# Graph layer: mean of edge and source messages, residual, layer norm

A Trainium2 kernel in raw Bass, and a series of changes to it. Each change is traced through the code, then its result is given.

The kernel runs five engine streams ordered only by semaphores, over `ROUNDS` rounds of up to twelve 1,024-edge chunks in five segments. For each chunk SP loads edge rows, DVE builds a one-hot of the destinations, PE multiplies the two into a `chunk_ps` bank, and DVE adds the bank into a window of `sums`. A chunks also gather their source rows. For the remaining groups DVE makes keys, PE transposes them through `turn_ps`, ACT spreads them, PE counts destination and source pairs in `count_ps`, and ACT moves the counts out; PE applies them to `x_parts` into `x_ps`, which `add_group` adds. After the rounds come a guarded fallback path, the weight products, the mean, the residual and the normalization.

## The inputs

The reference program's inputs, by name, type and shape:

~~~text
x: float32 [6250, 128]
src: int32 [206250]
dst: int32 [206250]
edge_attr_128: float32 [206250, 128]
L0_gnn_W_node: float32 [128, 128]
L0_gnn_b_node: float32 [128]
L0_gnn_W_edge: float32 [128, 128]
L0_gnn_b_edge: float32 [128]
L0_gnn_W_msg: float32 [128, 128]
L0_gnn_b_msg: float32 [128]
~~~

## The kernel

This version passes the check below. Parts that the changes do not touch are left out, as marked.

~~~python
from contextlib import ExitStack
import concourse.bass as bass
from concourse import mybir
ALU = mybir.AluOpType
ACT = mybir.ActivationFunctionType
AX = mybir.AxisListType
F32 = mybir.dt.float32
BF16 = mybir.dt.bfloat16
I32 = mybir.dt.int32
P = 128
D = 128
EPS = 1e-5
CH = 1024
J = CH // P
W = 64
WN = 2
WE = 125
NB = 250
PB = NB // WN
BATCH = 25
SEGS = PB // BATCH
FILL = 5
FILLS = BATCH // FILL
HOT_CUTS = (0, 3, FILLS)
ROW = 550
A_ROUND, B_ROUND = 4, 8
SEG_CHUNKS = [[("A", 0), ("B", 0), ("B", 1)], [("A", 1), ("B", 2), ("B", 3)], [("A", 2), ("B", 4), ("B", 5)],
              [("A", 3), ("B", 6)], [("B", 7)]]
PER_ROUND = A_ROUND + B_ROUND
EDGE_SLOTS = 4
SPLIT_B = (1, 3, 5, 6, 7)
PART_SLOTS = 2
ONEHOT_SLOTS = 3
GATHER_SLOTS = 2
CHUNK_BANKS = 2
M_BANKS = 4
SPAN = 5
ACT_SHARE = 2
SPLIT_BLOCKS = 7
def gnn_layer(nc, x, src, dst, edge_attr, w_node, b_node, w_edge, b_edge, w_msg, b_msg, out):
    N = x.shape[0]
    E = edge_attr.shape[0]
    NFULL = E // CH
    OWN = NFULL * CH
    REPEATED = CH - (E - OWN)
    NCH = NFULL + 1
    GROUPS = N // NB
    SPANS = GROUPS // SPAN
    ROUNDS = (2 * GROUPS + 1) // 3
    G0 = GROUPS - ROUNDS
    CA = A_ROUND * ROUNDS
    LAST_B = NCH - CA - B_ROUND * (ROUNDS - 1)
    PAIRS = (ROUNDS - 3) // 2
    XB = -(-N // P)
    KEYS = WN * XB
    KPAD = -(-KEYS // 4) * 4
    WINDOWS = -(-N // W)
    NP = WINDOWS * W
    NROW = E // ROW
    T1 = NCH - P
    assert N % NB == 0 and NB % WN == 0 and FILL * KEYS <= 512
# ... lines 62 to 65 left out
    with ExitStack() as ctx:
        def sb(name, shape, dt=F32):
            return ctx.enter_context(nc.sbuf_tensor(name, shape, dt))
        def psum(name):
            return ctx.enter_context(nc.psum_tensor(name, [P, 512], F32))
        def sem(name):
            return ctx.enter_context(nc.semaphore(name))
        sums = sb("sums", [P, 2, NP])
        x_parts = sb("x_parts", [P, 3, XB, D], BF16)
        COUNTS = XB * NB
# ... lines 76 to 78 left out
        HALF = COUNTS // 2
# ... lines 80 to 82 left out
        def early(n, dt=F32):
            at = place[0]
            place[0] += n
            assert place[0] <= HALF
            return region[:, at:at + n].bitcast(dt) if dt != F32 else region[:, at:at + n]
# ... lines 88 to 161 left out
        fb_rel = sb("fb_rel", [P, J])[:, :]
        fb_pos = sb("fb_pos", [P, J])[:, :]
        fb_node = win_dst[1][:, 0:WN * GROUPS].bitcast(F32)
        chunk_ps = [psum(f"chunk_ps{k}") for k in range(CHUNK_BANKS)]
        count_ps = [psum(f"count_ps{k}") for k in range(M_BANKS)]
        x_ps = psum("x_ps")
        turn_ps = psum("turn_ps")
        firsts_in = sem("firsts_in")
        dst_in = sem("dst_in")
        src_first_in = sem("src_first_in")
        src_in = sem("src_in")
        x_raw_in = sem("x_raw_in")
        small_in = sem("small_in")
# ... lines 175 to 265 left out
        out_pairs = out.rearrange("(g p h) d -> g p h d", p=PB, h=WN)
        def at_least(eng, s, n):
            if not isinstance(n, int) or n > 0:
                eng.wait_ge(s, n)
        def in_turn(eng, count, step):
            step(0, 0, 0, False)
            step(1, 0, 1, False)
            with eng.Fori(0, (count - 3) // 2) as i:
                step(i * 2 + 2, i + 1, 0, False)
                step(i * 2 + 3, i + 1, 1, False)
            step(count - 1, (count - 1) // 2, 0, True)
        def chunks_of(last):
            segs, pos = [], 0
            for seg in SEG_CHUNKS:
                mine = []
                for kind, n in seg:
                    if kind == "A" or not last or n < LAST_B:
                        mine.append((kind, n, pos))
                        pos += 1
                segs.append(mine)
            return segs
        def chunk_id(m, kind, n):
            return m * A_ROUND + n if kind == "A" else m * B_ROUND + n + CA
        def after(m, last, pos, ahead):
            flat = [c for seg in chunks_of(last) for c in seg]
            if pos + ahead < len(flat):
                kind, n, _ = flat[pos + ahead]
                return m, kind, n
            if last:
                return None
            kind, n, _ = [c for seg in chunks_of(False) for c in seg][pos + ahead - len(flat)]
            return m + 1, kind, n
        SPLIT_POS = [pos for seg in chunks_of(False) for kind, n, pos in seg if kind == "B" and n in SPLIT_B]
        def is_split(kind, n):
            return kind == "B" and n in SPLIT_B
        def halves(words):
            both = words.bitcast(BF16).rearrange("p j (d h) -> p j d h", h=2)
            return both[:, :, :, 0], both[:, :, :, 1]
        def onehot_bf(slot):
            return onehot[:, slot, 0:J // 2, :].rearrange("p j w -> p (j w)").bitcast(BF16).rearrange("p (j w) -> p j w", j=J)
        A_POS = [pos for seg in chunks_of(False) for kind, n, pos in seg if kind == "A"]
        BLOCK_CUTS = [XB * s // SEGS for s in range(SEGS + 1)]
        def rows_before(half, odd):
            return half * 3 + (4 if odd else 2)
        block = ctx.enter_context(nc.Block())
        @block.sync
        def _(sp):
# ... lines 313 to 325 left out
            for w, a in enumerate((w_node, w_edge, w_msg)):
                sp.dma_start(weights[:, w, :], a).then_inc(small_in, 16)
            for w, a in enumerate((b_node, b_edge)):
                sp.dma_start(bias_col[:, w:w + 1], a.rearrange("(d a) -> d a", a=1)).then_inc(small_in, 16)
            sp.dma_start(bias_m[:, :], b_msg.rearrange("(a d) -> a d", a=1)).then_inc(small_in, 16)
            def load(m, half, odd, last):
                for seg in chunks_of(last):
                    for kind, n, pos in seg:
                        t = m * PER_ROUND + pos
                        k = pos % EDGE_SLOTS
                        at_least(sp, chunk_done, t - EDGE_SLOTS + 1)
                        final = last and kind == "B" and n == LAST_B - 1
                        sp.dma_start(edges[:, k, :, :], edge_last if final else edge_rows[chunk_id(m, kind, n)]).then_inc(edge_in[k], 16)
                        if isinstance(m, int) and m == 0 and pos == 1:
                            sp.dma_start(src_col[:, A_ROUND:CA, :], src[A_ROUND * CH:CA * CH].rearrange("(c p j) -> p c j", p=P, j=J)).then_inc(src_in, 16)
                            sp.wait_ge(x_zeroed, 1)
                            whole = N // P
                            sp.dma_start(x_raw[:, 0:whole * D].rearrange("p (b d) -> p b d", d=D), x[0:whole * P, :].rearrange("(b p) d -> p b d", p=P)).then_inc(x_raw_in, 16)
                            sp.dma_start(x_raw[0:N - whole * P, whole * D:XB * D], x[whole * P:N, :]).then_inc(x_raw_in, 16)
            in_turn(sp, ROUNDS, load)
            sp.wait_ge(x_mm, ROUNDS - 1)
# ... lines 347 to 352 left out
                def fb_load(c, edge_part, dst_part, src_part):
                    sp.wait_ge(fb_chunk_done, c + 1)
                    sp.dma_start(edges[:, 0, :, :], edge_part).then_inc(fb_edge_in, 16)
                    sp.dma_start(fb_dst_int, dst_part.rearrange("a (p j) -> p (a j)", j=J)).then_inc(fb_col_in, 16)
                    sp.dma_start(fb_src_int, src_part.rearrange("a (p j) -> p (a j)", j=J)).then_inc(fb_col_in, 16)
                    sp.dma_start(fb_row_int, dst_part.to_broadcast([PB, CH])).then_inc(fb_row_in, 16)
# ... lines 359 to 371 left out
        def _(pool):
            pool.iota(iota_bf[:, :], pattern=[[1, P]], base=0, channel_multiplier=0, allow_small_or_imprecise_dtypes=True).then_inc(consts, 1)
            pool.iota(iota_we[:, :], pattern=[[1, P]], base=0, channel_multiplier=0, allow_small_or_imprecise_dtypes=True).then_inc(consts, 1)
            pool.iota(iota_p[:, :], pattern=[[0, 1]], base=0, channel_multiplier=1, allow_small_or_imprecise_dtypes=True).then_inc(consts, 1)
            pool.iota(penalty, pattern=[[1, CH]], base=0, channel_multiplier=0, allow_small_or_imprecise_dtypes=True).then_inc(consts, 1)
            pool.iota(window_node[:, :], pattern=[[NB, GROUPS + 1]], base=0, channel_multiplier=WN, allow_small_or_imprecise_dtypes=True).then_inc(consts, 1)
            def pass_waits():
                pool.sem_inc(passed, 1)
            def gather(slot, columns, copied, copied_value, done):
                pool.tensor_copy(src_idx[:, slot, :], columns).then_inc(copied, 1)
                pool.wait_ge(copied, copied_value)
                pass_waits()
                for j in range(J):
                    pool.indirect_dma_start(out=gathered[:, slot, j, :], out_offset=None, in_=x[:, :],
                                            in_offset=bass.IndirectOffsetOnAxis(ap=src_idx[:, slot, j:j + 1], axis=0)).then_inc(done, 16)
            def gather_chunk(m, n):
# ... lines 388 to 393 left out
                gather(slot, src_col[:, bass.ds(m * A_ROUND + n, 1), :].rearrange("p a j -> p (a j)"), idx_copied,
                       m * A_ROUND + n + 1, x_in[slot])
            def search_row(job, group):
                at_least(pool, row_counted, job)
                pass_waits()
                pool.tensor_copy(row_idx[:, :], row_start_int[:, bass.ds(group, 1)]).then_inc(row_idx_set, 1)
                pool.wait_ge(row_idx_set, job + 1)
                pass_waits()
                pool.indirect_dma_start(out=rows[:, :], out_offset=None, in_=dst.rearrange("(r e) -> r e", e=ROW),
                                        in_offset=bass.IndirectOffsetOnAxis(ap=row_idx[:, 0:1], axis=1)).then_inc(row_in, 16)
            def load_windows(kind, number, arrays):
                pool.wait_ge(start_ready[kind], number + 1)
                pass_waits()
                for to, array in arrays:
                    pool.indirect_dma_start(out=to[:, :], out_offset=None, in_=array.rearrange("(r e) -> r e", e=WE),
                                            in_offset=bass.IndirectOffsetOnAxis(ap=start_int[kind][:, 0:1], axis=1)).then_inc(win_in[kind], 16)
# ... lines 410 to 434 left out
            def add_bias(made, done):
                with pool.Fori(0, SPANS) as s:
                    shape = [PB, SPAN * WN, D]
                    pool.wait_ge(done, s + 1)
                    pool.tensor_tensor(bias_rows, has_edge[:, bass.ds(s * (SPAN * WN), SPAN * WN)].rearrange("p (k a) -> p k a", a=1).to_broadcast(shape),
                                       bias_row[:, :].rearrange("p (a d) -> p a d", a=1).to_broadcast(shape), ALU.mult).then_inc(made, 1)
                    pool.wait_ge(made, s + 1)
                    span = resid[:, bass.ds(s * (SPAN * WN), SPAN * WN), :]
# ... lines 443 to 460 left out
        @block.tensor
        def _(pe):
            pe.wait_ge(firsts_ready, 1)
            pe.matmul(count_ps[2][:, 0:NROW], ones[0:1, :], scratch[0:1, :], start=True, stop=True).then_inc(firsts_spread, 1)
            pe.wait_ge(small_in, 96)
            pe.wait_ge(ident_ready, 2)
            pe.transpose(turn_ps[:, 0:D], weights[:, 2, :], ident[:, :]).then_inc(wm_turned, 1)
            pe.wait_ge(rel_nat_ready, 1)
            for t, n in ((0, P), (1, T1)):
                turned = count_ps[t][:, :].bitcast(BF16).rearrange("p (j c) -> p j c", j=J)
                for j in range(J):
                    mm = pe.transpose(turned[:, j, 0:n], rel_nat[0:n, t, j:CH:J], ident_bf[0:n, 0:n])
            mm.then_inc(rel_turned, 1)
            pe.wait_ge(wm_ready, 1)
            for k in range(2):
                pe.matmul(turn_ps[:, k * D:(k + 1) * D], weights[:, k, :], wm_t[:, :], start=True, stop=True)
            pe.matmul(turn_ps[0:PB, 2 * D:3 * D], bias_rep[:, 0:PB], wm_t[:, :], start=True, stop=False)
            pe.matmul(turn_ps[0:PB, 2 * D:3 * D], ones[0:1, 0:PB], bias_m[:, :], start=False, stop=True).then_inc(weights_mm, 1)
            def chunk_matmuls(bank, kinds, hot):
                for kind, rows_of in kinds:
                    for j in range(J):
                        mm = pe.matmul(bank[:, kind * W:(kind + 1) * W], rows_of[:, j, :], hot[:, j, :], start=(j == 0), stop=(j == J - 1))
                return mm
            def chunk(m, kind, n, pos):
                t = m * PER_ROUND + pos
                k = pos % EDGE_SLOTS
                pe.wait_ge(onehot_ready, t + 1)
                at_least(pe, chunk_added, t - CHUNK_BANKS + 1)
                pe.wait_ge(edge_in[k], (m * (PER_ROUND // EDGE_SLOTS) + (pos // EDGE_SLOTS + 1)) * 16)
                if is_split(kind, n):
                    part_slot = SPLIT_B.index(n) % PART_SLOTS
                    pe.wait_ge(split_ready, m * len(SPLIT_B) + (SPLIT_B.index(n) + 1))
                    lower, upper = halves(edge_rest[:, part_slot, :, :])
                    parts = (halves(edges[:, k, :, :])[1], upper, lower)
                    for p, part in enumerate(parts):
                        for j in range(J):
                            mm = pe.matmul(chunk_ps[pos % CHUNK_BANKS][:, W:2 * W], part[:, j, :], onehot_bf(pos % ONEHOT_SLOTS)[:, j, :],
                                           start=(p == 0 and j == 0), stop=(p == len(parts) - 1 and j == J - 1))
                    mm.then_inc(chunk_done, 1)
                    return
                kinds = [(1, edges[:, k, :, :])]
                if kind == "A":
                    slot = n % GATHER_SLOTS
                    pe.wait_ge(x_in[slot], (m * (A_ROUND // GATHER_SLOTS) + (n // GATHER_SLOTS + 1)) * (16 * J))
                    kinds.append((0, gathered[:, slot, :, :]))
                chunk_matmuls(chunk_ps[pos % CHUNK_BANKS], kinds, onehot[:, pos % ONEHOT_SLOTS, :, :]).then_inc(chunk_done, 1)
            pe.wait_ge(prologue_done, 1)
            def turn_keys(m):
                pe.wait_ge(keys_ready, m + 1)
                at_least(pe, keys_spread, m)
                turned = turn_ps[:, :].bitcast(BF16)
                pe.transpose(turned[0:WE, 0:PB], row_bf[:, :], ident_bf[0:PB, 0:PB])
                pe.transpose(turned[0:WE, P:P + PB], key_bf[:, :], ident_bf[0:PB, 0:PB]).then_inc(keys_turned, 1)
            def count_batch(m, s):
                for f in range(FILLS):
                    if f in HOT_CUTS:
                        pe.wait_ge(hots_ready, m * (2 * SEGS) + (2 * s + HOT_CUTS.index(f) + 1))
                    fill = s * FILLS + f
                    bank = fill % M_BANKS
                    if fill >= M_BANKS:
                        pe.wait_ge(bank_moved, m * (SEGS * FILLS) + (fill - M_BANKS + 1))
                    else:
                        before = max(q for q in range(SEGS * FILLS) if q % M_BANKS == bank)
                        at_least(pe, bank_moved, (m - 1) * (SEGS * FILLS) + (before + 1))
                    for w in range(FILL):
                        win = f * FILL + w
                        mm = pe.matmul(count_ps[bank][:, w * KEYS:(w + 1) * KEYS], row_hot[0:WE, win, :], key_hot[0:WE, win, 0:KEYS],
                                       start=True, stop=True)
                    mm.then_inc(bank_filled, 1)
            def apply_x(g, odd, s):
                if s == 0:
                    pe.wait_ge(bank_moved, (g + 1) * (SEGS * FILLS))
                    at_least(pe, x_added, g)
                for b in range(BLOCK_CUTS[s], BLOCK_CUTS[s + 1]):
                    for part in range(3):
                        mm = pe.matmul(x_ps[:, 0:NB], x_parts[:, part, b, :], counts[odd][:, b, :],
                                       start=(b == 0 and part == 0), stop=(b == XB - 1 and part == 2))
                if s == SEGS - 1:
                    mm.then_inc(x_mm, 1)
            def step(m, half, odd, last):
                first = isinstance(m, int) and m == 0
                for s, seg in enumerate(chunks_of(last)):
                    for kind, n, pos in seg:
                        chunk(m, kind, n, pos)
                        if first and pos == CHUNK_BANKS - 1:
                            turn_keys(0)
                    count_batch(m, s)
                    if isinstance(m, int) and m == 1 and s == 0:
                        pe.wait_ge(x_lo, XB // SPLIT_BLOCKS)
                    if not first:
                        apply_x(m - 1, 1 - odd, s)
                    if s == 2 and not last:
                        turn_keys(m + 1)
            in_turn(pe, ROUNDS, step)
            pe.wait_ge(caps_ready, 1)
            sums_of = chunk_ps[0]
            pe.wait_ge(chunk_added, NCH)
            pe.matmul(sums_of[0:1, 0:2], ones[:, 0:1], captured[:, 0:2], start=True, stop=True)
            pe.matmul(sums_of[0:1, 2:3], ones[0:CA, 0:1], captured[0:CA, 0:1], start=True, stop=True)
            pe.matmul(sums_of[0:1, 3:3 + ROUNDS], ones[0:PB, 0:1], captured[0:PB, 2:2 + ROUNDS], start=True, stop=True)
            pe.matmul(sums_of[0:1, 64:64 + WN * GROUPS], ones[0:PB, 0:1], degree[:, :], start=True, stop=True).then_inc(caps_summed, 1)
            for s in range(SEGS):
                apply_x(ROUNDS - 1, 0, s)
            pe.wait_ge(flag_ready, 1)
            flag = pe.value_load(flag_int[0:1, 0:1], min_val=0, max_val=1)
            with pe.If(flag > 0):
                with pe.Fori(0, NCH) as c:
                    with pe.Fori(0, WINDOWS) as w:
                        pe.wait_ge(fb_edge_in, (c + 1) * 16)
                        pe.wait_ge(fb_x_in, (c + 1) * (16 * J))
                        pe.wait_ge(fb_onehot, c * WINDOWS + w + 1)
                        chunk_matmuls(chunk_ps[0], [(1, edges[:, 0, :, :]), (0, gathered[:, 0, :, :])], onehot[:, 0, :, :]).then_inc(fb_mm, 1)
            def apply_weights(g, i):
                if i != 1:
                    pe.wait_ge(applied_moved, g + 1 if i == 0 else g)
                for k in range(2):
                    mm = pe.matmul(count_ps[i % 2][:, 0:NB], w_both[:, k, :], sums[:, k, bass.ds(g * NB, NB)], start=(k == 0), stop=(k == 1))
                mm.then_inc(applied_mm, 1)
            def turn_applied(g, i):
                pe.wait_ge(applied_moved, g + 2)
                if i != 1:
                    pe.wait_ge(resid_ready, (g + 1 if i == 0 else g) * WN)
                for h in range(WN):
                    mm = pe.transpose(count_ps[2 + i % 2][0:PB, h * D:(h + 1) * D], applied[i % 2][:, h:NB:WN], ident[:, :])
                mm.then_inc(applied_turned, 1)
# ... lines 586 to 593 left out
        def _(dve):
            steps = [0]
            def link(ins):
                steps[0] += 1
                ins.then_inc(dve_chain, 1)
                dve.wait_ge(dve_chain, steps[0])
# ... lines 600 to 603 left out
            dve.wait_ge(consts, 5)
            dve.tensor_scalar(node_half[:, :], window_node[:, :], -0.5, None, ALU.add).then_inc(half_ready, 1)
            dve.tensor_scalar(ident[:, :], iota_we[:, :], iota_p[:, 0:1], None, ALU.is_equal).then_inc(ident_ready, 1)
            dve.tensor_scalar(ident_bf[:, :], iota_we[:, :], iota_p[:, 0:1], None, ALU.is_equal).then_inc(ident_ready, 1)
            dve.wait_ge(firsts_in, 48)
            dve.tensor_copy(scratch[0:1, :], firsts_int[:, :]).then_inc(firsts_ready, 1)
# ... lines 610 to 618 left out
            def row_starts(g0, g1):
                at = row_start[:, g0:g1]
                link(dve.tensor_scalar(at, row_count[:, g0:g1], float(ROW) / 2, float(NROW) * ROW / 2 - ROW, ALU.mult, ALU.add))
                link(dve.tensor_scalar(at, at, 0.0, float(E - ROW), ALU.max, ALU.min))
                link(dve.tensor_copy(row_start_int[:, g0:g1], at))
                link(dve.tensor_scalar(row_middle[:, g0:g1], at, float(ROW // 2), None, ALU.add))
                dve.sem_inc(offsets_ready, 1)
            dve.wait_ge(rows_before_ready, 2)
            row_starts(G0, G0 + 2)
            dve.wait_ge(small_in, 96)
            dve.wait_ge(wm_turned, 1)
            dve.tensor_copy(wm_t[:, :], turn_ps[:, 0:D])
            link(dve.tensor_scalar(bias_rep[:, :], ones[:, :], bias_col[:, 0:1], bias_col[:, 1:2], ALU.mult, ALU.add))
            dve.sem_inc(wm_ready, 1)
            dve.wait_ge(rel_turned, 1)
            for t, n in ((0, P), (1, T1)):
                turned = count_ps[t][:, :].bitcast(BF16).rearrange("p (j c) -> p c j", j=J)
                link(dve.tensor_copy(rel_col[:, t * P:t * P + n, :], turned[:, 0:n, :]))
            dve.wait_ge(weights_mm, 1)
            dve.tensor_copy(w_both[:, :, :], turn_ps[:, 0:2 * D].rearrange("p (k d) -> p k d", k=2))
            link(dve.tensor_copy(bias_row[:, :], turn_ps[0:PB, 2 * D:3 * D]))
            dve.sem_inc(prologue_done, 1)
            def count_captured():
                inside = penalty.bitcast(BF16)[:, 0:CH]
                for t, n in ((0, P), (1, T1)):
                    link(dve.tensor_scalar(inside[0:n, :], rel_nat[0:n, t, :], 0.0, None, ALU.is_ge))
                    link(dve.scalar_tensor_tensor(inside[0:n, :], rel_nat[0:n, t, :], float(W), inside[0:n, :], ALU.is_lt, ALU.mult,
                                                  accum_out=captured[0:n, t:t + 1]))
            def find_start(job, kind, group):
                dve.wait_ge(row_counted, job + 1)
                dve.scalar_tensor_tensor(start_tmp[:, :], sign_sum[:, :], 0.5, row_middle[:, bass.ds(group, 1)], ALU.mult, ALU.add).then_inc(start_step, 1)
                dve.wait_ge(start_step, job * 2 + 1)
                dve.tensor_scalar(start[kind][:, :], start_tmp[:, :], float(E - WE), 0.0, ALU.min, ALU.max).then_inc(start_step, 1)
                dve.wait_ge(start_step, job * 2 + 2)
                dve.tensor_copy(start_int[kind][:, :], start[kind][:, :]).then_inc(start_ready[kind], 1)
            def count_degree(kind, group, unit):
                for h in range(WN):
                    dve.tensor_scalar(held[:, h, :], rel_key[:, :], float(unit * h), None, ALU.is_equal, ALU.add,
                                      accum_out=degree[:, bass.ds(group * WN + h, 1)]).then_inc(degree_step, 1)
            def make_keys(m, jobs):
                group = m + G0
                dve.wait_ge(win_in[0], (m + 1) * 32)
                at_least(dve, keys_turned, m)
                dve.tensor_scalar(src_block[:, :], win_src[:, :], 7, None, ALU.logical_shift_right).then_inc(key_step, 1)
                dve.tensor_scalar(src_row[:, :], win_src[:, :], P - 1, None, ALU.bitwise_and).then_inc(key_step, 1)
                at_least(dve, degree_step, jobs * WN)
                dve.tensor_scalar(rel_key[:, :], win_dst[0][:, :], window_node[:, bass.ds(group, 1)], float(XB), ALU.subtract, ALU.mult).then_inc(key_step, 1)
                dve.tensor_scalar(early_edge[:, :], iota_we[0:PB, 0:WE], start[0][:, 0:1], float(CA * CH), ALU.add, ALU.is_lt).then_inc(key_step, 1)
                dve.wait_ge(key_step, m * 6 + 4)
                dve.tensor_tensor(key[:, :], rel_key[:, :], src_block[:, :], ALU.add).then_inc(key_step, 1)
                dve.tensor_copy(row_bf[:, :], src_row[:, :]).then_inc(key_step, 1)
                dve.wait_ge(key_step, m * 6 + 6)
                dve.scalar_tensor_tensor(key_bf[:, :], early_edge[:, :], 1024.0, key[:, :], ALU.mult, ALU.add).then_inc(keys_ready, 1)
                count_degree(0, group, XB)
                dve.wait_ge(degree_step, jobs * WN + WN)
                dve.wait_ge(keys_ready, m + 1)
                dve.tensor_scalar(held[:, WN, :], key_bf[:, :], 0.0, None, ALU.is_ge).then_inc(keys_used, 1)
                dve.wait_ge(keys_used, m * 2 + 1)
                dve.scalar_tensor_tensor(held[:, WN, :], key_bf[:, :], float(KEYS), held[:, WN, :], ALU.is_lt, ALU.mult,
                                         accum_out=captured[0:PB, bass.ds(m + 2, 1)]).then_inc(keys_used, 1)
                dve.wait_ge(keys_used, m * 2 + 2)
            def only_degrees(k, jobs):
                dve.wait_ge(win_in[1], (k + 1) * 16)
                at_least(dve, degree_step, jobs * WN)
                dve.tensor_scalar(rel_key[:, :], win_dst[1][:, :], window_node[:, bass.ds(k, 1)], None, ALU.subtract).then_inc(only_step, 1)
                dve.wait_ge(only_step, k + 1)
                count_degree(1, k, 1)
            def degrees_before(half, odd):
                return half * 3 + (3 if odd else 1)
            def make_hots(m, odd, s):
                if s == 0:
                    dve.wait_ge(keys_spread, m + 1)
                for f0, f1 in zip(HOT_CUTS, HOT_CUTS[1:]):
                    at_least(dve, bank_filled, m * (SEGS * FILLS) + ((s - 1) * FILLS + f1))
# ... lines 693 to 700 left out
            def make_onehot(m, kind, n, pos):
                t = m * PER_ROUND + pos
                at_least(dve, chunk_done, t - ONEHOT_SLOTS + 1)
                rel = rel_col[:, bass.ds(chunk_id(m, kind, n), 1), :]
                to = onehot_bf(pos % ONEHOT_SLOTS) if is_split(kind, n) else onehot[:, pos % ONEHOT_SLOTS, :, :]
                dve.tensor_tensor(to, iota_bf[:, 0:W].rearrange("p (a w) -> p a w", a=1).to_broadcast([P, J, W]),
                                  rel.rearrange("p a j -> p j a").to_broadcast([P, J, W]), ALU.is_equal).then_inc(onehot_ready, 1)
            def split_edges(m, n, pos):
# ... lines 709 to 714 left out
                at_least(dve, chunk_done, before)
                dve.wait_ge(edge_in[k], (m * (PER_ROUND // EDGE_SLOTS) + (pos // EDGE_SLOTS + 1)) * 16)
                rest = edge_rest[:, part_slot, :, :]
                lower, upper = halves(rest)
                dve.tensor_tensor(rest, edges[:, k, :, :], halves(edges[:, k, :, :])[1], ALU.subtract).then_inc(split_step, 1)
                dve.wait_ge(split_step, m * len(SPLIT_B) + (index + 1))
                dve.tensor_tensor(lower, rest, upper, ALU.subtract).then_inc(split_ready, 1)
            def add_chunk(m, kind, n, pos, groups_added):
                t = m * PER_ROUND + pos
                at = dve.value_load(base_int[0:1, bass.ds(chunk_id(m, kind, n), 1)], min_val=0, max_val=NP - W)
                at_least(dve, chunk_added, t)
                at_least(dve, x_added, groups_added)
                dve.wait_ge(chunk_done, t + 1)
                k0, kn = (0, 2) if kind == "A" else (1, 1)
                to = sums[:, k0:2, bass.ds(at, W)]
                dve.tensor_tensor(to, to, chunk_ps[pos % CHUNK_BANKS][:, k0 * W:2 * W].rearrange("p (k w) -> p k w", k=kn), ALU.add).then_inc(chunk_added, 1)
            def add_group(g, chunks):
                at_least(dve, chunk_added, chunks)
                dve.wait_ge(x_mm, g + 1)
                to = sums[:, 0, bass.ds((g + G0) * NB, NB)]
                dve.tensor_tensor(to, to, x_ps[:, 0:NB], ALU.add).then_inc(x_added, 1)
            def split_rest(to, part, seen, signal):
                wide = SPLIT_BLOCKS * D
                for k in range(XB // SPLIT_BLOCKS):
                    dve.wait_ge(seen, k + 1)
                    dve.tensor_tensor(to(k), x_raw[:, k * wide:(k + 1) * wide],
                                      x_parts[:, part, k * SPLIT_BLOCKS:(k + 1) * SPLIT_BLOCKS, :].rearrange("p b d -> p (b d)"),
                                      ALU.subtract).then_inc(signal, 1)
            def step(m, half, odd, last):
                first = isinstance(m, int) and m == 0
                second = isinstance(m, int) and m == 1
                groups_added = m - 1 if not (first or second) else 0
                for s, seg in enumerate(chunks_of(last)):
                    if s == 0 and not first and not second:
                        add_group(m - 2, m * PER_ROUND - 1)
                    for kind, n, pos in seg:
                        if pos > 0:
                            back = [c for sg in chunks_of(last) for c in sg][pos - 1]
                            add_chunk(m, back[0], back[1], back[2], groups_added)
                        elif not first:
                            back = [c for sg in chunks_of(False) for c in sg][-1]
                            add_chunk(m - 1, back[0], back[1], back[2], groups_added)
                        ahead = after(m, last, pos, ONEHOT_SLOTS - 1)
# ... lines 758 to 766 left out
                    elif not last:
                        make_hots(m + 1, 1 - odd, 0)
                    if s == 0 and odd:
                        only_degrees(half, degrees_before(half, 1) - 1)
                    if s == 1 and not last:
                        make_keys(m + 1, degrees_before(half, odd))
                    if s == 2 and not odd and not last:
                        find_start(rows_before(half, 0), 1, half)
                    if s == 3 and not last:
                        find_start(rows_before(half, odd) + (0 if odd else 1), 0, m + (G0 + 2))
                    if first and s == 0:
                        split_rest(lambda k: x_raw[:, k * SPLIT_BLOCKS * D:(k + 1) * SPLIT_BLOCKS * D], 0, x_hi, x_rest)
                    if first and s == 2:
                        split_rest(lambda k: x_parts[:, 2, k * SPLIT_BLOCKS:(k + 1) * SPLIT_BLOCKS, :].rearrange("p b d -> p (b d)"), 1, x_mid, x_lo)
            make_onehot(0, "A", 0, 0)
            make_onehot(0, "B", 0, 1)
            link(dve.memset(sums[:, 1, :], 0.0))
            find_start(0, 0, G0)
            count_captured()
            make_keys(0, 0)
            find_start(1, 0, G0 + 1)
            dve.wait_ge(rows_before_ready, GROUPS + 1)
            row_starts(0, G0)
            row_starts(G0 + 2, GROUPS + 1)
            make_hots(0, 0, 0)
            dve.wait_ge(sums_zeroed, 1)
            in_turn(dve, ROUNDS, step)
# ... lines 794 to 804 left out
            dve.tensor_copy(flag_int[:, :], totals[:, 3:4]).then_inc(flag_ready, 1)
            dve.tensor_scalar(has_edge[:, :], degree[:, :], 1.0, None, ALU.min).then_inc(has_edge_ready, 1)
            add_group(ROUNDS - 2, NCH)
            dve.wait_ge(x_added, ROUNDS - 1)
            add_group(ROUNDS - 1, NCH)
            dve.wait_ge(flag_ready, 1)
            dve.wait_ge(x_added, ROUNDS)
            flag = dve.value_load(flag_int[0:1, 0:1], min_val=0, max_val=1)
            with dve.If(flag > 0):
# ... lines 814 to 818 left out
                def fb_chunk(c, last):
                    dve.wait_ge(fb_col_in, (c + 1) * 32)
                    dve.tensor_copy(fb_rel, fb_dst_int).then_inc(fb_moved, 1)
                    if last:
                        dve.wait_ge(fb_moved, c * (WINDOWS + 1) + 1)
                        dve.tensor_scalar(fb_pos, iota_p[:, 0:1].to_broadcast([P, J]), float(J), None, ALU.mult).then_inc(fb_chain, 1)
                        dve.wait_ge(fb_chain, 3)
                        dve.tensor_tensor(fb_pos, fb_pos, iota_we[:, 0:J], ALU.add).then_inc(fb_chain, 1)
# ... lines 827 to 831 left out
                    with dve.Fori(0, WINDOWS) as w:
# ... lines 833 to 836 left out
                        dve.wait_ge(fb_onehot, n + 1)
                        dve.tensor_scalar(fb_rel, fb_rel, -float(W), None, ALU.add).then_inc(fb_moved, 1)
                        dve.wait_ge(fb_mm, n + 1)
                        to = sums[:, :, bass.ds(w * W, W)]
                        dve.tensor_tensor(to, to, chunk_ps[0][:, 0:2 * W].rearrange("p (k w) -> p k w", k=2), ALU.add).then_inc(fb_added, 1)
                        dve.wait_ge(fb_added, n + 1)
                    e0 = REPEATED if last else 0
# ... lines 844 to 868 left out
            def add_message(g, i):
                dve.wait_ge(applied_turned, g + 2)
                for h in range(WN):
                    k = g * WN + h
                    row = resid[:, bass.ds(k, 1), :].rearrange("p a d -> p (a d)")
                    dve.scalar_tensor_tensor(row, count_ps[2 + i % 2][0:PB, h * D:(h + 1) * D], recip[:, bass.ds(k, 1)], row, ALU.mult, ALU.add).then_inc(resid_ready, 1)
            def take_stats(g):
                dve.wait_ge(resid_ready, (g + 2) * WN)
                for h in range(WN):
                    k = g * WN + h
                    dve.bn_stats(stats[:, bass.ds(k, 1), :].rearrange("p a s -> p (a s)"),
                                 resid[:, bass.ds(k, 1), :].rearrange("p a d -> p (a d)")).then_inc(stats_done, 1)
            def columns(of, s):
                return of[:, bass.ds(s * (SPAN * WN), SPAN * WN)]
# ... lines 883 to 897 left out
            def make_scale(s):
                dve.wait_ge(std_ready, s + 1)
                dve.reciprocal(columns(rstd, s), columns(stddev, s)).then_inc(rstd_ready, 1)
                dve.wait_ge(rstd_ready, s + 1)
                dve.scalar_tensor_tensor(columns(shift, s), columns(mean, s), -1.0, columns(rstd, s), ALU.mult, ALU.mult).then_inc(shift_ready, 1)
            def span_stats(s, first):
                dve.wait_ge(resid_biased, s + 2)
                for i in range(SPAN):
# ... lines 906 to 920 left out
        def _(act):
            def round_part(part, seen, signal):
                wide = SPLIT_BLOCKS * D
                for k in range(XB // SPLIT_BLOCKS):
                    if seen is not None:
                        act.wait_ge(seen, k + 1)
                    act.copy(x_parts[:, part, k * SPLIT_BLOCKS:(k + 1) * SPLIT_BLOCKS, :].rearrange("p b d -> p (b d)"),
                             x_raw[:, k * wide:(k + 1) * wide]).then_inc(signal, 1)
            def count_row(job, group):
                act.wait_ge(row_in, (job + 1) * 16)
                at_least(act, start_step, job * 2)
                act.activation(row_signs[:, :], rows[:, :], ACT.Sign, bias=node_half[:, bass.ds(group, 1)], scale=-1.0,
                               accum_out=sign_sum[:, :]).then_inc(row_counted, 1)
            def spread_keys(m, odd):
                act.wait_ge(keys_turned, m + 1)
                turned = turn_ps[:, :].bitcast(BF16)
                at_least(act, bank_filled, (m - 1) * (SEGS * FILLS))
                for four, at in ((row4, 0), (key4, P)):
                    ins = act.copy(four[0:WE, odd, :, :], turned[0:WE, at:at + PB].rearrange("p (w a) -> p w a", a=1).to_broadcast([WE, PB, 4]))
                ins.then_inc(keys_spread, 1)
            def move_bank(m, odd, fill):
                act.wait_ge(bank_filled, m * (SEGS * FILLS) + (fill + 1))
                act.copy(counts[odd][:, :, fill * FILL * WN:(fill + 1) * FILL * WN],
                         count_ps[fill % M_BANKS][:, 0:FILL * KEYS].rearrange("p (n b) -> p b n", b=XB)).then_inc(bank_moved, 1)
            def step(m, half, odd, last):
                first = isinstance(m, int) and m == 0
                for s in range(SEGS):
                    if s == 0:
                        at_least(act, x_mm, m - 1)
                    if s == 1 and first:
                        round_part(1, x_rest, x_mid)
                    if s == 0 and isinstance(m, int) and m == 1:
                        act.wait_ge(x_lo, XB // SPLIT_BLOCKS)
                    if s == 2 and not odd and not last:
                        count_row(rows_before(half, 0), half)
                    if s == 3 and not last:
                        spread_keys(m + 1, 1 - odd)
# ... lines 958 to 960 left out
            def count_samples(groups, before):
                for k, g in enumerate(groups):
                    at_least(act, rows_before_ready, before + k)
                    act.activation(row_signs[:, 0:NROW], firsts[0:PB, :], ACT.Sign, bias=node_half[:, g:g + 1], scale=-1.0,
                                   accum_out=row_count[:, g:g + 1]).then_inc(rows_before_ready, 1)
# ... lines 966 to 974 left out
            count_row(0, G0)
            act.wait_ge(row_counted, 1)
            count_samples(others[len(others) // 2:], 2 + len(others) // 2)
            act.wait_ge(rows_before_ready, GROUPS + 1)
            count_row(1, G0 + 1)
            spread_keys(0, 0)
            act.wait_ge(x_raw_in, 32)
            round_part(0, None, x_hi)
            act.wait_ge(prologue_done, 1)
            in_turn(act, ROUNDS, step)
            def move_applied(s, i):
                g = s * SPAN + i
                act.wait_ge(applied_mm, g + 1)
                if i != 1:
                    act.wait_ge(applied_turned, g + 1 if i == 0 else g)
                act.copy(applied[i % 2], count_ps[i % 2][:, 0:NB]).then_inc(applied_moved, 1)
            def take_roots(s):
                act.wait_ge(var_ready, s + 1)
                cols = bass.ds(s * (SPAN * WN), SPAN * WN)
                act.activation(stddev[:, cols], var_eps[:, cols], ACT.Sqrt).then_inc(std_ready, 1)
            def normalize(s, i0, i1):
                act.wait_ge(shift_ready, s + 1)
                for i in range(i0, i1):
                    k = s * (SPAN * WN) + i
                    row = resid[:, bass.ds(k, 1), :].rearrange("p a d -> p (a d)")
                    act.activation(row, row, ACT.Identity, bias=shift[:, bass.ds(k, 1)], scale=rstd[:, bass.ds(k, 1)]).then_inc(y_ready, 1)
# ... lines 1001 to 1010 left out
_INS = ["x", "src", "dst", "edge_attr_128", "L0_gnn_W_node", "L0_gnn_b_node", "L0_gnn_W_edge", "L0_gnn_b_edge",
        "L0_gnn_W_msg", "L0_gnn_b_msg"]
def kernel(**inputs):
# ... lines 1014 to 1019 left out
    for name in _INS:
        a = _np.ascontiguousarray(inputs[name])
        arrays[f"in_{name}_dram"] = a
        args.append(nc.dram_tensor(f"in_{name}_dram", a.shape, _mybir.dt.from_np(a.dtype), kind="ExternalInput").ap())
    out = nc.dram_tensor("out_dram", inputs["x"].shape, _mybir.dt.float32, kind="ExternalOutput").ap()
# ... lines 1025 to 1028 left out
~~~

## The check

Each version is built for the chip and then run in the instruction-level simulator with its race detector on. The run must end, and the outputs must be finite and agree with the reference within bounds. A version can fail by a data race (a PSUM bank conflict among them), a semaphore race, a deadlock, NaN or inf, wrong values, a read of memory that it has not written, or a refusal by the build. The simulator fills memory that was never written with NaN and refuses most reads of bytes that still belong to an earlier tile.

## Change 1, to the kernel above

~~~diff
--- before.py
+++ after.py
@@ -21,14 +21,14 @@
 SEGS = PB // BATCH
 FILL = 5
 FILLS = BATCH // FILL
-HOT_CUTS = (0, 3, FILLS)
+HOT_CUTS = (0, 2, FILLS)
 ROW = 550
 A_ROUND, B_ROUND = 4, 8
 SEG_CHUNKS = [[("A", 0), ("B", 0), ("B", 1)], [("A", 1), ("B", 2), ("B", 3)], [("A", 2), ("B", 4), ("B", 5)],
               [("A", 3), ("B", 6)], [("B", 7)]]
 PER_ROUND = A_ROUND + B_ROUND
 EDGE_SLOTS = 4
-SPLIT_B = (1, 3, 5, 6, 7)
+SPLIT_B = (1, 3, 5, 7)
 PART_SLOTS = 2
 ONEHOT_SLOTS = 3
 GATHER_SLOTS = 2
~~~

The change moves the middle entry of `HOT_CUTS` from 3 to 2 and removes chunk 6 from `SPLIT_B`. Two things are to be checked: whether `make_hots` and `count_batch` agree on the `hots_ready` count and the windows behind it, and whether `split_edges` waits for the last reader of each `edge_rest` slot under the four-entry `SPLIT_B`.

`HOT_CUTS` is (0, 2, 5), still two pieces. `make_hots` loops over the pairs (0, 2) and (2, 5). `count_batch` waits on `hots_ready` at f = 0 and f = 2, for 10m + 2s + 1 and 10m + 2s + 2, two a segment. Fills 0 and 1 read windows 0 to 9, fills 2 to 4 read windows 10 to 24. For the next batch `make_hots` waits until `bank_filled` counts 2, then 5, fills of the batch before, so each piece waits for the fills that read it.

`SPLIT_B` (1, 3, 5, 7) stands at positions 2, 5, 8 and 11 in slots 0, 1, 0, 1, so a slot comes back six chunks later, across rounds of 12 too. Before it writes `rest`, `split_edges` waits for chunk t's `edge_in`. SP issues that load after `chunk_done` t - 3, so PE has finished chunk t - 6. `split_ready` counts by `len(SPLIT_B)` = 4. B6 leaves `is_split`, and `make_onehot` and `chunk` both turn to the float32 one-hot for it.

Verdict: it passes the check.

Result: the version passed the check.

## Change 2, to the kernel above

~~~diff
--- before.py
+++ after.py
@@ -32,7 +32,7 @@
 PART_SLOTS = 2
 ONEHOT_SLOTS = 3
 GATHER_SLOTS = 2
-CHUNK_BANKS = 2
+CHUNK_BANKS = 3
 M_BANKS = 4
 SPAN = 5
 ACT_SHARE = 2
@@ -165,7 +165,8 @@
         chunk_ps = [psum(f"chunk_ps{k}") for k in range(CHUNK_BANKS)]
         count_ps = [psum(f"count_ps{k}") for k in range(M_BANKS)]
         x_ps = psum("x_ps")
-        turn_ps = psum("turn_ps")
+        turn_ps = chunk_ps[CHUNK_BANKS - 1]
+        weights_ps = x_ps
         firsts_in = sem("firsts_in")
         dst_in = sem("dst_in")
         src_first_in = sem("src_first_in")
@@ -295,6 +296,8 @@
                 return None
             kind, n, _ = [c for seg in chunks_of(False) for c in seg][pos + ahead - len(flat)]
             return m + 1, kind, n
+        TURN_POS = 9
+        assert (TURN_POS + CHUNK_BANKS - 1) % CHUNK_BANKS == CHUNK_BANKS - 1 and PER_ROUND % CHUNK_BANKS == 0
         SPLIT_POS = [pos for seg in chunks_of(False) for kind, n, pos in seg if kind == "B" and n in SPLIT_B]
         def is_split(kind, n):
             return kind == "B" and n in SPLIT_B
@@ -464,7 +467,7 @@
             pe.matmul(count_ps[2][:, 0:NROW], ones[0:1, :], scratch[0:1, :], start=True, stop=True).then_inc(firsts_spread, 1)
             pe.wait_ge(small_in, 96)
             pe.wait_ge(ident_ready, 2)
-            pe.transpose(turn_ps[:, 0:D], weights[:, 2, :], ident[:, :]).then_inc(wm_turned, 1)
+            pe.transpose(weights_ps[:, 0:D], weights[:, 2, :], ident[:, :]).then_inc(wm_turned, 1)
             pe.wait_ge(rel_nat_ready, 1)
             for t, n in ((0, P), (1, T1)):
                 turned = count_ps[t][:, :].bitcast(BF16).rearrange("p (j c) -> p j c", j=J)
@@ -473,19 +476,23 @@
             mm.then_inc(rel_turned, 1)
             pe.wait_ge(wm_ready, 1)
             for k in range(2):
-                pe.matmul(turn_ps[:, k * D:(k + 1) * D], weights[:, k, :], wm_t[:, :], start=True, stop=True)
-            pe.matmul(turn_ps[0:PB, 2 * D:3 * D], bias_rep[:, 0:PB], wm_t[:, :], start=True, stop=False)
-            pe.matmul(turn_ps[0:PB, 2 * D:3 * D], ones[0:1, 0:PB], bias_m[:, :], start=False, stop=True).then_inc(weights_mm, 1)
+                pe.matmul(weights_ps[:, k * D:(k + 1) * D], weights[:, k, :], wm_t[:, :], start=True, stop=True)
+            pe.matmul(weights_ps[0:PB, 2 * D:3 * D], bias_rep[:, 0:PB], wm_t[:, :], start=True, stop=False)
+            pe.matmul(weights_ps[0:PB, 2 * D:3 * D], ones[0:1, 0:PB], bias_m[:, :], start=False, stop=True).then_inc(weights_mm, 1)
             def chunk_matmuls(bank, kinds, hot):
                 for kind, rows_of in kinds:
                     for j in range(J):
                         mm = pe.matmul(bank[:, kind * W:(kind + 1) * W], rows_of[:, j, :], hot[:, j, :], start=(j == 0), stop=(j == J - 1))
                 return mm
-            def chunk(m, kind, n, pos):
+            def chunk(m, kind, n, pos, last):
                 t = m * PER_ROUND + pos
                 k = pos % EDGE_SLOTS
                 pe.wait_ge(onehot_ready, t + 1)
                 at_least(pe, chunk_added, t - CHUNK_BANKS + 1)
+                if pos == TURN_POS + CHUNK_BANKS - 1 and not last:
+                    pe.wait_ge(keys_spread, m + 2)
+                if isinstance(m, int) and m == 0 and pos == CHUNK_BANKS - 1:
+                    pe.wait_ge(keys_spread, 1)
                 pe.wait_ge(edge_in[k], (m * (PER_ROUND // EDGE_SLOTS) + (pos // EDGE_SLOTS + 1)) * 16)
                 if is_split(kind, n):
                     part_slot = SPLIT_B.index(n) % PART_SLOTS
@@ -507,7 +514,8 @@
             pe.wait_ge(prologue_done, 1)
             def turn_keys(m):
                 pe.wait_ge(keys_ready, m + 1)
-                at_least(pe, keys_spread, m)
+                if not (isinstance(m, int) and m == 0):
+                    pe.wait_ge(chunk_added, (m - 1) * PER_ROUND + TURN_POS)
                 turned = turn_ps[:, :].bitcast(BF16)
                 pe.transpose(turned[0:WE, 0:PB], row_bf[:, :], ident_bf[0:PB, 0:PB])
                 pe.transpose(turned[0:WE, P:P + PB], key_bf[:, :], ident_bf[0:PB, 0:PB]).then_inc(keys_turned, 1)
@@ -541,16 +549,16 @@
                 first = isinstance(m, int) and m == 0
                 for s, seg in enumerate(chunks_of(last)):
                     for kind, n, pos in seg:
-                        chunk(m, kind, n, pos)
-                        if first and pos == CHUNK_BANKS - 1:
+                        chunk(m, kind, n, pos, last)
+                        if first and pos == 1:
                             turn_keys(0)
+                        if pos == TURN_POS and not last:
+                            turn_keys(m + 1)
                     count_batch(m, s)
                     if isinstance(m, int) and m == 1 and s == 0:
                         pe.wait_ge(x_lo, XB // SPLIT_BLOCKS)
                     if not first:
                         apply_x(m - 1, 1 - odd, s)
-                    if s == 2 and not last:
-                        turn_keys(m + 1)
             in_turn(pe, ROUNDS, step)
             pe.wait_ge(caps_ready, 1)
             sums_of = chunk_ps[0]
@@ -627,7 +635,7 @@
             row_starts(G0, G0 + 2)
             dve.wait_ge(small_in, 96)
             dve.wait_ge(wm_turned, 1)
-            dve.tensor_copy(wm_t[:, :], turn_ps[:, 0:D])
+            dve.tensor_copy(wm_t[:, :], weights_ps[:, 0:D])
             link(dve.tensor_scalar(bias_rep[:, :], ones[:, :], bias_col[:, 0:1], bias_col[:, 1:2], ALU.mult, ALU.add))
             dve.sem_inc(wm_ready, 1)
             dve.wait_ge(rel_turned, 1)
@@ -635,8 +643,8 @@
                 turned = count_ps[t][:, :].bitcast(BF16).rearrange("p (j c) -> p c j", j=J)
                 link(dve.tensor_copy(rel_col[:, t * P:t * P + n, :], turned[:, 0:n, :]))
             dve.wait_ge(weights_mm, 1)
-            dve.tensor_copy(w_both[:, :, :], turn_ps[:, 0:2 * D].rearrange("p (k d) -> p k d", k=2))
-            link(dve.tensor_copy(bias_row[:, :], turn_ps[0:PB, 2 * D:3 * D]))
+            dve.tensor_copy(w_both[:, :, :], weights_ps[:, 0:2 * D].rearrange("p (k d) -> p k d", k=2))
+            link(dve.tensor_copy(bias_row[:, :], weights_ps[0:PB, 2 * D:3 * D]))
             dve.sem_inc(prologue_done, 1)
             def count_captured():
                 inside = penalty.bitcast(BF16)[:, 0:CH]
~~~

The change adds a third chunk bank, lets `turn_ps` share it, moves the prologue's weight products to `x_ps`, and calls `turn_keys` at `TURN_POS` under new waits. Two things are to be checked: whether the shared bank holds no unread chunk sum or unread keys whenever `turn_keys` or `chunk` writes it, and whether the new `keys_spread` and `chunk_added` waits can always be met without a cycle.

`PER_ROUND` is 12, so chunk t writes bank t % 3, and it waits for `chunk_added` t - 2, which covers chunk t - 3. Bank 2 serves positions 2, 5, 8, 11 and `turn_ps`. `turn_keys(m + 1)` follows position 9 and waits for `chunk_added` 12m + 9, position 8 included. ACT reads the keys in `spread_keys(m + 1)`, and position 11 waits for `keys_spread` m + 2 before it writes. `turn_keys(0)` follows position 1, before any chunk has used bank 2, and position 2 waits for `keys_spread` 1. The prologue's products sit in `x_ps`, read before `prologue_done`.

The `chunk_added` wait needs DVE to add position 8, which DVE does at position 9 without waiting for `keys_turned` m + 2. `keys_ready` m + 2 comes from segment 1. `spread_keys(m + 1)` needs `keys_turned` m + 2 and `bank_filled` 25m, which PE raises before position 11. For round 0, `make_keys(0, 0)` and `spread_keys(0, 0)` stand ahead of `in_turn`. Each of these waits looks back, so no circle forms.

Verdict: it passes the check.

Result: the version passed the check.

## Change 3, on top of change 2

This one passes the check and is taken as given; later changes start from it.

~~~diff
--- before.py
+++ after.py
@@ -21,14 +21,14 @@
 SEGS = PB // BATCH
 FILL = 5
 FILLS = BATCH // FILL
-HOT_CUTS = (0, 3, FILLS)
+HOT_CUTS = (0, 2, FILLS)
 ROW = 550
 A_ROUND, B_ROUND = 4, 8
 SEG_CHUNKS = [[("A", 0), ("B", 0), ("B", 1)], [("A", 1), ("B", 2), ("B", 3)], [("A", 2), ("B", 4), ("B", 5)],
               [("A", 3), ("B", 6)], [("B", 7)]]
 PER_ROUND = A_ROUND + B_ROUND
 EDGE_SLOTS = 4
-SPLIT_B = (1, 3, 5, 6, 7)
+SPLIT_B = (1, 3, 5, 7)
 PART_SLOTS = 2
 ONEHOT_SLOTS = 3
 GATHER_SLOTS = 2
@@ -338,8 +338,12 @@
                         k = pos % EDGE_SLOTS
                         at_least(sp, chunk_done, t - EDGE_SLOTS + 1)
                         final = last and kind == "B" and n == LAST_B - 1
+                        if isinstance(m, int) and m == 0 and pos == 2:
+                            sp.wait_ge(row_counted, 1)
+                        if isinstance(m, int) and m == 0 and pos == 3:
+                            sp.wait_ge(win_in[0], 32)
                         sp.dma_start(edges[:, k, :, :], edge_last if final else edge_rows[chunk_id(m, kind, n)]).then_inc(edge_in[k], 16)
-                        if isinstance(m, int) and m == 0 and pos == 1:
+                        if isinstance(m, int) and m == 0 and pos == 3:
                             sp.dma_start(src_col[:, A_ROUND:CA, :], src[A_ROUND * CH:CA * CH].rearrange("(c p j) -> p c j", p=P, j=J)).then_inc(src_in, 16)
                             sp.wait_ge(x_zeroed, 1)
                             whole = N // P
@@ -677,7 +681,8 @@
                 dve.tensor_copy(row_bf[:, :], src_row[:, :]).then_inc(key_step, 1)
                 dve.wait_ge(key_step, m * 6 + 6)
                 dve.scalar_tensor_tensor(key_bf[:, :], early_edge[:, :], 1024.0, key[:, :], ALU.mult, ALU.add).then_inc(keys_ready, 1)
-                count_degree(0, group, XB)
+            def count_keys(m, jobs):
+                count_degree(0, m + G0, XB)
                 dve.wait_ge(degree_step, jobs * WN + WN)
                 dve.wait_ge(keys_ready, m + 1)
                 dve.tensor_scalar(held[:, WN, :], key_bf[:, :], 0.0, None, ALU.is_ge).then_inc(keys_used, 1)
@@ -731,7 +736,8 @@
                 t = m * PER_ROUND + pos
                 at = dve.value_load(base_int[0:1, bass.ds(chunk_id(m, kind, n), 1)], min_val=0, max_val=NP - W)
                 at_least(dve, chunk_added, t)
-                at_least(dve, x_added, groups_added)
+                if kind == "A":
+                    at_least(dve, x_added, groups_added)
                 dve.wait_ge(chunk_done, t + 1)
                 k0, kn = (0, 2) if kind == "A" else (1, 1)
                 to = sums[:, k0:2, bass.ds(at, W)]
@@ -753,9 +759,9 @@
                 second = isinstance(m, int) and m == 1
                 groups_added = m - 1 if not (first or second) else 0
                 for s, seg in enumerate(chunks_of(last)):
-                    if s == 0 and not first and not second:
-                        add_group(m - 2, m * PER_ROUND - 1)
                     for kind, n, pos in seg:
+                        if pos == 1 and not first and not second:
+                            add_group(m - 2, m * PER_ROUND)
                         if pos > 0:
                             back = [c for sg in chunks_of(last) for c in sg][pos - 1]
                             add_chunk(m, back[0], back[1], back[2], groups_added)
@@ -778,13 +784,15 @@
                         only_degrees(half, degrees_before(half, 1) - 1)
                     if s == 1 and not last:
                         make_keys(m + 1, degrees_before(half, odd))
+                    if s == 4 and not last:
+                        count_keys(m + 1, degrees_before(half, odd))
                     if s == 2 and not odd and not last:
                         find_start(rows_before(half, 0), 1, half)
                     if s == 3 and not last:
                         find_start(rows_before(half, odd) + (0 if odd else 1), 0, m + (G0 + 2))
-                    if first and s == 0:
+                    if first and s == 1:
                         split_rest(lambda k: x_raw[:, k * SPLIT_BLOCKS * D:(k + 1) * SPLIT_BLOCKS * D], 0, x_hi, x_rest)
-                    if first and s == 2:
+                    if first and s == 3:
                         split_rest(lambda k: x_parts[:, 2, k * SPLIT_BLOCKS:(k + 1) * SPLIT_BLOCKS, :].rearrange("p b d -> p (b d)"), 1, x_mid, x_lo)
             make_onehot(0, "A", 0, 0)
             make_onehot(0, "B", 0, 1)
@@ -792,6 +800,7 @@
             find_start(0, 0, G0)
             count_captured()
             make_keys(0, 0)
+            count_keys(0, 0)
             find_start(1, 0, G0 + 1)
             dve.wait_ge(rows_before_ready, GROUPS + 1)
             row_starts(0, G0)
@@ -956,6 +965,9 @@
                     if s == 0:
                         at_least(act, x_mm, m - 1)
                     if s == 1 and first:
+                        act.wait_ge(x_raw_in, 32)
+                        round_part(0, None, x_hi)
+                    if s == 2 and first:
                         round_part(1, x_rest, x_mid)
                     if s == 0 and isinstance(m, int) and m == 1:
                         act.wait_ge(x_lo, XB // SPLIT_BLOCKS)
@@ -986,8 +998,6 @@
             act.wait_ge(rows_before_ready, GROUPS + 1)
             count_row(1, G0 + 1)
             spread_keys(0, 0)
-            act.wait_ge(x_raw_in, 32)
-            round_part(0, None, x_hi)
             act.wait_ge(prologue_done, 1)
             in_turn(act, ROUNDS, step)
             def move_applied(s, i):
~~~

## Change 4, on top of change 3

~~~diff
--- before.py
+++ after.py
@@ -21,14 +21,14 @@
 SEGS = PB // BATCH
 FILL = 5
 FILLS = BATCH // FILL
-HOT_CUTS = (0, 2, FILLS)
+HOT_CUTS = (0, 3, FILLS)
 ROW = 550
 A_ROUND, B_ROUND = 4, 8
 SEG_CHUNKS = [[("A", 0), ("B", 0), ("B", 1)], [("A", 1), ("B", 2), ("B", 3)], [("A", 2), ("B", 4), ("B", 5)],
               [("A", 3), ("B", 6)], [("B", 7)]]
 PER_ROUND = A_ROUND + B_ROUND
 EDGE_SLOTS = 4
-SPLIT_B = (1, 3, 5, 7)
+SPLIT_B = (1, 3, 5, 6, 7)
 PART_SLOTS = 2
 ONEHOT_SLOTS = 3
 GATHER_SLOTS = 2
~~~

The change sets the middle entry of `HOT_CUTS` back to 3 and puts chunk 6 back into `SPLIT_B`, keeping the reordered schedule. Two things are to be checked: whether `split_edges` never overwrites an `edge_rest` slot that PE has still to read with five split chunks a round, and whether the `bank_filled` and `hots_ready` waits around `make_hots` stay satisfiable and sufficient.

`SPLIT_B` (1, 3, 5, 6, 7) stands at positions 2, 5, 8, 10 and 11 in slots 0, 1, 0, 1, 0. A slot comes back after 6, 5, 3, 7 or, from position 11 to the next round's 2, 3 chunks. `split_edges` waits for chunk t's `edge_in`, whose load SP issues after `chunk_done` t - 3, so readers four or more chunks back are done. For distance 3, DVE takes up the chunk two on with `ahead = after(m, last, pos, ONEHOT_SLOTS - 1)` behind `add_chunk` of the position before, whose `chunk_done` wait, counted from the ahead chunk, is t - 2 and covers chunk t - 3.

`HOT_CUTS` (0, 3, 5) keeps two pieces a segment: PE waits on `hots_ready` at f = 0 and f = 3. `make_hots` waits for 3, then 5, fills of the batch before, the readers of windows 0 to 14 and 15 to 24. Inside `count_batch` those fills wait only for earlier hots and `bank_moved`, and `move_bank` waits on `bank_filled`. In round 0 ACT's segment 1 runs `round_part(0, None, x_hi)`, which itself waits for nothing, behind `x_raw_in` 32 from SP, and ACT's segment 2 awaits `x_rest` from DVE's segment 1, so the moves go on.

Verdict: it passes the check.

Result: the version passed the check.
